# Raw Bass kernel: four Mamba layers software-pipelined over 16 token tiles, followed by layer norm, top-1 MoE and a second layer norm

A Trainium2 kernel in raw Bass, reviewed for correctness before it was run.

## The reference

~~~python
import numpy as np
import jax
import jax.numpy as jnp
def _softmax(x, axis=-1):
    return jax.nn.softmax(x, axis=axis)
def _gelu(x):
    return jax.nn.gelu(x, approximate=True)
def _silu(x):
    return jax.nn.silu(x)
def _sigmoid(x):
    return jax.nn.sigmoid(x)
def _layernorm(x, axis=-1, eps=1e-05):
    m = jnp.mean(x, axis=axis, keepdims=True)
    v = jnp.var(x, axis=axis, keepdims=True)
    return (x - m) / jnp.sqrt(v + eps)
def _scatter_add(tgt, idx, src, axis=0):
    return tgt.at[idx].add(src)
def _segment_sum(src, seg, n):
    return jax.ops.segment_sum(src, seg, n)
kernel_name = 'mk_seq_postln_d1_jaxref_r8_36794d'
def setup_inputs(seed: int=0):
    np.random.seed(seed)
    _w = jnp.asarray
    def _L0_attn_setup():
        import jax, jax.numpy as jnp
        import numpy as np
        N_LAYERS = 4
        D_MODEL = 128
        D_INNER = 256
        D_STATE = 16
        D_CONV = 4
        DT_RANK = 64
        BATCH = 2
        SEQLEN = 64
        def _silu(v):
            return v * jax.nn.sigmoid(v)
        def _causal_conv(u, w, b):
            up = jnp.pad(u, ((0, 0), (D_CONV - 1, 0), (0, 0)))
            k = w.T[:, None, :]
            out = jax.lax.conv_general_dilated(up, k, window_strides=(1,), padding='VALID', dimension_numbers=('NWC', 'WIO', 'NWC'), feature_group_count=D_INNER)
            return out + b
        def _mamba_layer(x, wi, cw, cb, wx, wdt, bdt, Alog, Dp, wo):
            xz = jnp.einsum('bld,ed->ble', x, wi)
            u, z = jnp.split(xz, 2, axis=-1)
            u = _silu(_causal_conv(u, cw, cb))
            x_dbl = jnp.einsum('bld,ed->ble', u, wx)
            dt = x_dbl[..., :DT_RANK]
            Bm = x_dbl[..., DT_RANK:DT_RANK + D_STATE]
            Cm = x_dbl[..., DT_RANK + D_STATE:]
            delta = jax.nn.softplus(jnp.einsum('blr,dr->bld', dt, wdt) + bdt)
            A = -jnp.exp(Alog)
            dA = jnp.exp(jnp.einsum('bld,dn->bldn', delta, A))
            dBu = jnp.einsum('bld,bln->bldn', delta * u, Bm)
            def step(h, inp):
                dA_t, dBu_t, C_t = inp
                h = dA_t * h + dBu_t
                y = jnp.einsum('bdn,bn->bd', h, C_t)
                return (h, y)
            h0 = jnp.zeros((x.shape[0], D_INNER, D_STATE), x.dtype)
            _, ys = jax.lax.scan(step, h0, (dA.transpose(1, 0, 2, 3), dBu.transpose(1, 0, 2, 3), Cm.transpose(1, 0, 2)))
            y = ys.transpose(1, 0, 2) + u * Dp
            y = y * _silu(z)
            return jnp.einsum('bld,ed->ble', y, wo)
        key = jax.random.key(seed)
        ks = jax.random.split(key, 8)
        s = 0.02
        x = jax.random.normal(ks[0], (BATCH, SEQLEN, D_MODEL), jnp.float32)
        in_proj_w = jax.random.normal(ks[1], (N_LAYERS, 2 * D_INNER, D_MODEL), jnp.float32) * s
        conv_w = jax.random.normal(ks[2], (N_LAYERS, D_INNER, D_CONV), jnp.float32) * 0.1
        conv_b = jnp.zeros((N_LAYERS, D_INNER), jnp.float32)
        x_proj_w = jax.random.normal(ks[3], (N_LAYERS, DT_RANK + 2 * D_STATE, D_INNER), jnp.float32) * s
        dt_proj_w = jax.random.normal(ks[4], (N_LAYERS, D_INNER, DT_RANK), jnp.float32) * DT_RANK ** (-0.5)
        dt = jnp.exp(jax.random.uniform(ks[5], (N_LAYERS, D_INNER), jnp.float32) * (np.log(0.1) - np.log(0.001)) + np.log(0.001))
        dt_proj_b = jnp.log(jnp.expm1(dt))
        A_log = jnp.log(jnp.broadcast_to(jnp.arange(1, D_STATE + 1, dtype=jnp.float32), (N_LAYERS, D_INNER, D_STATE)))
        D = jnp.ones((N_LAYERS, D_INNER), jnp.float32)
        out_proj_w = jax.random.normal(ks[6], (N_LAYERS, D_MODEL, D_INNER), jnp.float32) * s
        return dict(x=x, in_proj_w=in_proj_w, conv_w=conv_w, conv_b=conv_b, x_proj_w=x_proj_w, dt_proj_w=dt_proj_w, dt_proj_b=dt_proj_b, A_log=A_log, D=D, out_proj_w=out_proj_w)
    _L0_attn_in = _L0_attn_setup()
    def _L0_ffn_setup():
        import jax, jax.numpy as jnp
        import numpy as np
        B, S, H, FFN, E = (2, 256, 128, 512, 8)
        key = jax.random.key(seed)
        k0, k1, k2, k3 = jax.random.split(key, 4)
        return {'hidden_states': jax.random.normal(k0, (B, S, H), dtype=jnp.float32), 'Wr': jax.random.normal(k1, (H, E), dtype=jnp.float32) * 0.02, 'br': jnp.zeros((E,), dtype=jnp.float32), 'W1': jax.random.normal(k2, (E, H, FFN), dtype=jnp.float32) * 0.02, 'W2': jax.random.normal(k3, (E, FFN, H), dtype=jnp.float32) * 0.02}
    _L0_ffn_in = _L0_ffn_setup()
    _d = {'L0_attn_x': _L0_attn_in['x'], 'L0_attn_in_proj_w': _L0_attn_in['in_proj_w'], 'L0_attn_conv_w': _L0_attn_in['conv_w'], 'L0_attn_conv_b': _L0_attn_in['conv_b'], 'L0_attn_x_proj_w': _L0_attn_in['x_proj_w'], 'L0_attn_dt_proj_w': _L0_attn_in['dt_proj_w'], 'L0_attn_dt_proj_b': _L0_attn_in['dt_proj_b'], 'L0_attn_A_log': _L0_attn_in['A_log'], 'L0_attn_D': _L0_attn_in['D'], 'L0_attn_out_proj_w': _L0_attn_in['out_proj_w'], 'L0_ffn_Wr': _L0_ffn_in['Wr'], 'L0_ffn_br': _L0_ffn_in['br'], 'L0_ffn_W1': _L0_ffn_in['W1'], 'L0_ffn_W2': _L0_ffn_in['W2']}
    _x0 = _d['L0_attn_x']
    _d['L0_attn_x'] = jax.random.normal(jax.random.fold_in(jax.random.key(seed), 1), (32, 256, 128), dtype=_x0.dtype)
    del _x0
    return _d
def reference(L0_attn_x, L0_attn_in_proj_w, L0_attn_conv_w, L0_attn_conv_b, L0_attn_x_proj_w, L0_attn_dt_proj_w, L0_attn_dt_proj_b, L0_attn_A_log, L0_attn_D, L0_attn_out_proj_w, L0_ffn_Wr, L0_ffn_br, L0_ffn_W1, L0_ffn_W2):
    def _L0_attn_ref(x, in_proj_w, conv_w, conv_b, x_proj_w, dt_proj_w, dt_proj_b, A_log, D, out_proj_w):
        import jax, jax.numpy as jnp
        import numpy as np
        N_LAYERS = 4
        D_MODEL = 128
        D_INNER = 256
        D_STATE = 16
        D_CONV = 4
        DT_RANK = 64
        BATCH = 2
        SEQLEN = 64
        def _silu(v):
            return v * jax.nn.sigmoid(v)
        def _causal_conv(u, w, b):
            up = jnp.pad(u, ((0, 0), (D_CONV - 1, 0), (0, 0)))
            k = w.T[:, None, :]
            out = jax.lax.conv_general_dilated(up, k, window_strides=(1,), padding='VALID', dimension_numbers=('NWC', 'WIO', 'NWC'), feature_group_count=D_INNER)
            return out + b
        def _mamba_layer(x, wi, cw, cb, wx, wdt, bdt, Alog, Dp, wo):
            xz = jnp.einsum('bld,ed->ble', x, wi)
            u, z = jnp.split(xz, 2, axis=-1)
            u = _silu(_causal_conv(u, cw, cb))
            x_dbl = jnp.einsum('bld,ed->ble', u, wx)
            dt = x_dbl[..., :DT_RANK]
            Bm = x_dbl[..., DT_RANK:DT_RANK + D_STATE]
            Cm = x_dbl[..., DT_RANK + D_STATE:]
            delta = jax.nn.softplus(jnp.einsum('blr,dr->bld', dt, wdt) + bdt)
            A = -jnp.exp(Alog)
            dA = jnp.exp(jnp.einsum('bld,dn->bldn', delta, A))
            dBu = jnp.einsum('bld,bln->bldn', delta * u, Bm)
            def step(h, inp):
                dA_t, dBu_t, C_t = inp
                h = dA_t * h + dBu_t
                y = jnp.einsum('bdn,bn->bd', h, C_t)
                return (h, y)
            h0 = jnp.zeros((x.shape[0], D_INNER, D_STATE), x.dtype)
            _, ys = jax.lax.scan(step, h0, (dA.transpose(1, 0, 2, 3), dBu.transpose(1, 0, 2, 3), Cm.transpose(1, 0, 2)))
            y = ys.transpose(1, 0, 2) + u * Dp
            y = y * _silu(z)
            return jnp.einsum('bld,ed->ble', y, wo)
        for i in range(N_LAYERS):
            x = _mamba_layer(x, in_proj_w[i], conv_w[i], conv_b[i], x_proj_w[i], dt_proj_w[i], dt_proj_b[i], A_log[i], D[i], out_proj_w[i])
        return x
    def _L0_ffn_ref(hidden_states, Wr, br, W1, W2):
        import jax, jax.numpy as jnp
        import numpy as np
        B, S, H, FFN, E = (2, 256, 128, 512, 8)
        b, s, h = hidden_states.shape
        x = hidden_states.reshape(-1, h)
        route = jax.nn.sigmoid(x @ Wr + br)
        max_prob = jnp.max(route, axis=1, keepdims=True)
        max_ind = jnp.argmax(route, axis=1)
        out = jnp.zeros_like(x)
        n_experts = Wr.shape[1]
        for e in range(n_experts):
            mask = (max_ind == e)[:, None].astype(x.dtype)
            y = jax.nn.gelu(x @ W1[e], approximate=False) @ W2[e]
            out = out + mask * y
        out = out * max_prob
        return out.reshape(b, s, h)
    x = L0_attn_x
    x = _layernorm(x + _L0_attn_ref(x, L0_attn_in_proj_w, L0_attn_conv_w, L0_attn_conv_b, L0_attn_x_proj_w, L0_attn_dt_proj_w, L0_attn_dt_proj_b, L0_attn_A_log, L0_attn_D, L0_attn_out_proj_w), axis=-1)
    x = _layernorm(x + _L0_ffn_ref(x, L0_ffn_Wr, L0_ffn_br, L0_ffn_W1, L0_ffn_W2), axis=-1)
    return x
_drawn_inputs = setup_inputs
def setup_inputs(seed=0):
    import zlib
    import numpy as np
    out = dict(_drawn_inputs(seed))
    spreads = {'L0_attn_conv_b': (0.0, 0.1), 'L0_attn_D': (1.0, 0.2), 'L0_ffn_br': (0.0, 0.273)}
    factors = {}
    for name, (base, spread) in spreads.items():
        noise = np.random.default_rng([zlib.crc32(name.encode()), seed]).standard_normal(out[name].shape)
        drawn = base * np.exp(spread * noise) if base else spread * noise
        out[name] = jnp.asarray(drawn.astype(out[name].dtype))
    for name, factor in factors.items():
        out[name] = (out[name] * factor).astype(out[name].dtype)
    return out
~~~

## The kernel

A first version; none has passed the check yet.

The kernel runs all 64 (tile, layer) steps as one pipeline. While step s scans its 16 states, the projections, convolution, gates and softplus of step s+1 run in the gaps. Two tiles alternate, so a layer's output is ready before the next layer of the same tile needs it. B and C rows are split into three bf16 parts and broadcast by a selector matmul, and the residual stays in SBUF. A second phase normalises each tile, routes it to one of eight experts with the FFN double-buffered, normalises again and stores.

~~~python
from contextlib import ExitStack
import numpy as np
import concourse.bass as bass
from concourse import mybir
ALU = mybir.AluOpType
ACT = mybir.ActivationFunctionType
F32 = mybir.dt.float32
BF16 = mybir.dt.bfloat16
AX_X = mybir.AxisListType.X
P = 128
LAYERS, D_MODEL, D_INNER, D_STATE, D_CONV, DT_RANK = 4, 128, 256, 16, 4, 64
SEQ = 256
T = 512
SPT = T // SEQ
BLK = T // P
HALVES = D_INNER // P
EXPERTS, FFN = 8, 512
FCH = FFN // P
EPS = 1e-5
STEPS_PER_PAIR = 2 * LAYERS
BC = 2 * D_STATE
PARTS = 3
SIGMOID_ONE = float(25 * np.log(2.0))
def layer_stack_moe(nc, x, w_in, w_bc, w_dt, w_delta, w_out, chan, a_log, sel, ident, w_r, b_r, w1, w2, out):
    tiles = x.shape[0] * x.shape[1] // T
    steps = tiles * LAYERS
    x_t = x.rearrange("s (b p) d -> (s b) p d", p=P).rearrange("(t b) p d -> t p b d", b=BLK)
    out_t = out.rearrange("s (b p) d -> (s b) p d", p=P).rearrange("(t b) p d -> t p b d", b=BLK)
    with ExitStack() as ctx:
        def sb(name, shape, dt=F32):
            return ctx.enter_context(nc.sbuf_tensor(name, shape, dt))
        def bank(name):
            return ctx.enter_context(nc.psum_tensor(name, [P, 512], F32))
        def sem(name):
            return ctx.enter_context(nc.semaphore(name))
        w_in_sb = sb("w_in_sb", [P, LAYERS, 2 * D_INNER])
        w_bc_sb = sb("w_bc_sb", [P, LAYERS, HALVES, PARTS * BC])
        w_dt_sb = sb("w_dt_sb", [P, LAYERS, HALVES, DT_RANK])
        w_delta_sb = sb("w_delta_sb", [DT_RANK, LAYERS, D_INNER])
        w_out_sb = sb("w_out_sb", [P, LAYERS, HALVES, D_MODEL])
        chan_sb = sb("chan_sb", [P, LAYERS, HALVES, D_CONV + 3])
        a_sb = sb("a_sb", [P, LAYERS * HALVES * D_STATE])
        a_exp = sb("a_exp", [P, LAYERS * HALVES * D_STATE])
        sel_sb = sb("sel_sb", [PARTS * BC, BC, P], BF16)
        ident_sb = sb("ident_sb", [P, P])
        w_r_sb = sb("w_r_sb", [P, EXPERTS])
        b_r_sb = sb("b_r_sb", [P, EXPERTS])
        w1_sb = sb("w1_sb", [P, EXPERTS, FFN])
        w2_sb = sb("w2_sb", [P, EXPERTS, FCH, D_MODEL])
        residual = sb("residual", [P, tiles * BLK, D_MODEL])
        x_stage = sb("x_stage", [P, 2, BLK, D_MODEL])
        layer_in = sb("layer_in", [P, 2, T])
        conv = sb("conv", [P, HALVES, T])
        u = sb("u", [P, 2, HALVES, T])
        z_gate = sb("z_gate", [P, 2, HALVES, T])
        bc_rest = sb("bc_rest", [PARTS * BC, T])
        bc_mid = sb("bc_mid", [PARTS * BC, T], BF16)
        bc_parts = sb("bc_parts", [PARTS * BC, 2, T], BF16)
        dt_rows = sb("dt_rows", [DT_RANK, T])
        sp_exp = sb("sp_exp", [P, HALVES, T])
        sp_relu = sb("sp_relu", [P, HALVES, T])
        delta = sb("delta", [P, 2, HALVES, T])
        du = sb("du", [P, 2, HALVES, T])
        dbu = sb("dbu", [P, 2, HALVES * T])
        h_state = sb("h_state", [P, 2, HALVES * T])
        c_bcast = sb("c_bcast", [P, 2, T])
        ch = sb("ch", [P, 2, HALVES, T])
        y_skip = sb("y_skip", [P, HALVES, T])
        gated = sb("gated", [P, HALVES, T])
        warm = sb("warm", [P, 1])
        ps_b, ps_c, ps_da0, ps_da1, ps_y0, ps_y1, ps_j0, ps_j1 = [bank(f"ps{i}") for i in range(8)]
        ps_da, ps_y = [ps_da0, ps_da1], [ps_y0, ps_y1]
        x1 = u
        x1_t = layer_in
        hid = sb("hid", [P, 2, FCH, T])
        moe = conv
        ln_stats = sb("ln_stats", [P, 2, BLK, 6])
        ln_mv = sb("ln_mv", [P, 2, BLK, 2])
        ln_rstd = sb("ln_rstd", [P, 2, BLK])
        var_eps = sb("var_eps", [P, 2, BLK])
        minus_half = sb("minus_half", [P, BLK])
        eps = sb("eps", [P, BLK])
        scratch = sb("scratch", [P, 1])
        lg = sb("lg", [P, BLK, EXPERTS])
        lg_max = sb("lg_max", [P, BLK])
        rank = sb("rank", [P, BLK, EXPERTS])
        prio = sb("prio", [P, BLK, EXPERTS])
        mask = sb("mask", [P, 2, BLK, EXPERTS])
        prob_t = sb("prob_t", [P, BLK])
        prob = sb("prob", [P, 2, BLK])
        names = ["w_loaded", "moe_loaded", "x_loaded0", "x_loaded1", "zeroed", "a_neg", "a_ready",
                 "in_mm", "out_mm", "u_mm", "z_mm", "bc_mm", "dt_mm", "delta_mm",
                 "b_ready", "c_ready", "y_mm",
                 "in_ready", "conv_init", "conv_tap", "conv_done",
                 "u_ready", "z_ready", "bc_hi", "bc_rest_s", "bc_mid_s", "bc_midrow", "bc_lo", "dt_ready",
                 "sp_abs", "sp_e", "sp_ln", "delta_ready", "du_ready",
                 "da_ready", "c_copied", "dbu_ready", "scanned", "ch_ready",
                 "y_taken", "gate_ready", "res_init", "res_done",
                 "st", "mv", "rs", "x1_ready", "xt_mm", "xt_ready", "lg_mm", "rt", "pr", "route_ready", "prob_ready", "var_s",
                 "hid_mm", "hid_ready", "ffn_mm", "ffn_taken", "moe_done", "fin", "st2", "mv2", "rs2", "o_ready", "stored0", "stored1"]
        S = {n: sem(n) for n in names}
        (w_loaded, moe_loaded, x_loaded0, x_loaded1, zeroed, a_neg, a_ready,
         in_mm, out_mm, u_mm, z_mm, bc_mm, dt_mm, delta_mm,
         b_ready, c_ready, y_mm,
         in_ready, conv_init, conv_tap, conv_done,
         u_ready, z_ready, bc_hi, bc_rest_s, bc_mid_s, bc_midrow, bc_lo, dt_ready,
         sp_abs, sp_e, sp_ln, delta_ready, du_ready,
         da_ready, c_copied, dbu_ready, scanned, ch_ready,
         y_taken, gate_ready, res_init, res_done,
         st, mv, rs, x1_ready, xt_mm, xt_ready, lg_mm, rt, pr, route_ready, prob_ready, var_s,
         hid_mm, hid_ready, ffn_mm, ffn_taken, moe_done, fin, st2, mv2, rs2, o_ready, stored0, stored1) = [S[n] for n in names]
        x_loaded, stored = [x_loaded0, x_loaded1], [stored0, stored1]
        WEIGHT_DMAS, MOE_DMAS = 10, 3
        def wait(eng, s, count):
            if isinstance(count, int) and count <= 0:
                return
            eng.wait_ge(s, count)
        def run_steps(eng, step):
            for s in range(2):
                step(s, s)
            loops = (steps - STEPS_PER_PAIR) // STEPS_PER_PAIR
            with eng.Fori(0, loops) as j:
                for k in range(2, 2 + STEPS_PER_PAIR):
                    step(j * STEPS_PER_PAIR + k, k % STEPS_PER_PAIR)
            for s in range(steps - 6, steps):
                step(s, s % STEPS_PER_PAIR)
        def tile_of(s, k):
            if isinstance(s, int):
                return (s // STEPS_PER_PAIR) * 2 + k % 2
            return (s - k) // (STEPS_PER_PAIR // 2) + k % 2
        def pair_of(s, k):
            return s // STEPS_PER_PAIR if isinstance(s, int) else (s - k) // STEPS_PER_PAIR
        block = ctx.enter_context(nc.Block())
        @block.sync
        def _(sp):
            for dst, src in ((ident_sb[:, :], ident), (w_in_sb[:, :, :], w_in), (chan_sb[:, :, :, :], chan),
                             (w_bc_sb[:, :, :, :], w_bc), (w_dt_sb[:, :, :, :], w_dt),
                             (w_delta_sb[:, :, :], w_delta), (a_sb[:, :], a_log), (sel_sb[:, :, :], sel),
                             (w_out_sb[:, :, :, :], w_out), (w_r_sb[:, :], w_r)):
                sp.dma_start(dst, src).then_inc(w_loaded, 16)
            for t in range(2):
                sp.dma_start(x_stage[:, t], x_t[t]).then_inc(x_loaded[t], 16)
            sp.dma_start(w1_sb[:, :, :], w1).then_inc(moe_loaded, 16)
            sp.dma_start(w2_sb[:, :, :, :], w2).then_inc(moe_loaded, 16)
            sp.dma_start(b_r_sb[:, :], b_r.rearrange("(a e) -> a e", a=1).to_broadcast([P, EXPERTS])).then_inc(moe_loaded, 16)
            with sp.Fori(1, tiles // 2) as j:
                for half in range(2):
                    copied = sp.snap(j * 2 + (half - 1))
                    sp.wait_ge(w_loaded, 16 * WEIGHT_DMAS)
                    sp.wait_ge(res_init, copied)
                    sp.dma_start(x_stage[:, half], x_t[bass.ds(j * 2 + half, 1)].rearrange("t p b d -> (t p) b d")
                                 ).then_inc(x_loaded[half], 16)
            with sp.Fori(0, tiles // 2) as j:
                for half in range(2):
                    made = sp.snap(j * 2 + (half + 1))
                    sp.wait_ge(w_loaded, 16 * WEIGHT_DMAS)
                    sp.wait_ge(o_ready, made)
                    sp.dma_start(out_t[bass.ds(j * 2 + half, 1)].rearrange("t p b d -> (t p) b d"),
                                 z_gate[:, half, 0, :].rearrange("p (b d) -> p b d", b=BLK)).then_inc(stored[half], 16)
            for half in range(2):
                sp.wait_ge(stored[half], 16 * (tiles // 2))
        @block.tensor
        def _(pe):
            def project_in(p, k):
                wait(pe, sp_abs, 4 * p)
                if k < 2:
                    pe.wait_ge(x_loaded[k % 2], pair_of(p, k) * 16 + 16)
                    for b in range(BLK):
                        last = pe.transpose(ps_j0[:, b * P:(b + 1) * P], x_stage[:, k % 2, b, :], ident_sb[:, :])
                    last.then_inc(in_mm, 1)
                else:
                    pe.wait_ge(gate_ready, p - 1)
                    for h in range(HALVES):
                        last = pe.matmul(ps_j0[:, :], w_out_sb[:, k // 2 - 1, h, :], gated[:, h, :],
                                         start=(h == 0), stop=(h == HALVES - 1))
                    last.then_inc(in_mm, 1)
            def project_out(s):
                pe.wait_ge(gate_ready, s + 1)
                pe.wait_ge(sp_abs, 4 * steps if isinstance(s, int) and s == steps - 1 else 4 * (s + 1) + 2)
                for b in range(BLK):
                    for h in range(HALVES):
                        last = pe.matmul(ps_j1[:, b * P:(b + 1) * P], gated[:, h, b * P:(b + 1) * P],
                                         w_out_sb[:, LAYERS - 1, h, :], start=(h == 0), stop=(h == HALVES - 1))
                last.then_inc(out_mm, 1)
            def half_in(p, k, dst, which, done):
                pe.matmul(dst[:, :], w_in_sb[:, k // 2, which * P:(which + 1) * P], layer_in[:, k % 2, :],
                          start=True, stop=True).then_inc(done, 1)
            def project_u(p, k):
                pe.wait_ge(in_ready, p + 1)
                wait(pe, sp_abs, 4 * p - 2)
                half_in(p, k, ps_j1, 0, u_mm)
                half_in(p, k, ps_j0, 1, u_mm)
            def project_z(p, k):
                pe.wait_ge(conv_done, 2 * p + 1)
                half_in(p, k, ps_j1, 2, z_mm)
                pe.wait_ge(conv_done, 2 * p + 2)
                half_in(p, k, ps_j0, 3, z_mm)
            def project_bc_dt(p, k):
                pe.wait_ge(u_ready, p + 1)
                pe.wait_ge(z_ready, 2 * p + 1)
                for h in range(HALVES):
                    last = pe.matmul(ps_j1[0:PARTS * BC, :], w_bc_sb[:, k // 2, h, :], u[:, k % 2, h, :],
                                     start=(h == 0), stop=(h == HALVES - 1))
                last.then_inc(bc_mm, 1)
                pe.wait_ge(z_ready, 2 * p + 2)
                for h in range(HALVES):
                    last = pe.matmul(ps_j0[0:DT_RANK, :], w_dt_sb[:, k // 2, h, :], u[:, k % 2, h, :],
                                     start=(h == 0), stop=(h == HALVES - 1))
                last.then_inc(dt_mm, 1)
            def project_delta(p, k):
                pe.wait_ge(dt_ready, p + 1)
                pe.wait_ge(bc_rest_s, p + 1)
                pe.matmul(ps_j1[:, :], w_delta_sb[:, k // 2, 0:P], dt_rows[:, :], start=True, stop=True).then_inc(delta_mm, 1)
                pe.matmul(ps_j0[:, :], w_delta_sb[:, k // 2, P:2 * P], dt_rows[:, :], start=True, stop=True).then_inc(delta_mm, 1)
            def broadcast(s, k, n):
                q = s * D_STATE + n
                if n == 0:
                    pe.wait_ge(bc_midrow, s + 1)
                    pe.wait_ge(bc_lo, s + 1)
                wait(pe, dbu_ready, q)
                pe.matmul(ps_b[:, :], sel_sb[:, n, :], bc_parts[:, k % 2, :], start=True, stop=True).then_inc(b_ready, 1)
                wait(pe, c_copied, q)
                pe.matmul(ps_c[:, :], sel_sb[:, D_STATE + n, :], bc_parts[:, k % 2, :], start=True, stop=True).then_inc(c_ready, 1)
            def sum_states(s, n):
                q = s * D_STATE + n
                pe.wait_ge(ch_ready, q + 1)
                if n == 0:
                    wait(pe, y_taken, s)
                for h in range(HALVES):
                    last = pe.matmul(ps_y[h][:, :], ident_sb[:, :], ch[:, q % 2 if isinstance(q, int) else n % 2, h, :],
                                     start=(n == 0), stop=(n == D_STATE - 1))
                last.then_inc(y_mm, 1)
            def step(s, k):
                k1 = (k + 1) % STEPS_PER_PAIR
                last_step = isinstance(s, int) and s == steps - 1
                for n in range(D_STATE):
                    broadcast(s, k, n)
                    if n == 4 and (k - 1) % STEPS_PER_PAIR >= STEPS_PER_PAIR - 2 and not (isinstance(s, int) and s == 0):
                        project_out(s - 1)
                    if not last_step:
                        if n == 4:
                            project_in(s + 1, k1)
                        if n == 5:
                            if (k - 1) % STEPS_PER_PAIR >= STEPS_PER_PAIR - 2 and not (isinstance(s, int) and s == 0):
                                pe.wait_ge(res_done, tile_of(s - 1, (k - 1) % STEPS_PER_PAIR) + 1)
                            project_u(s + 1, k1)
                        if n == 8:
                            project_z(s + 1, k1)
                        if n == 9:
                            project_bc_dt(s + 1, k1)
                        if n == 11:
                            project_delta(s + 1, k1)
                    if n >= 2:
                        sum_states(s, n - 2)
                sum_states(s, D_STATE - 2)
                sum_states(s, D_STATE - 1)
            pe.wait_ge(w_loaded, 16 * WEIGHT_DMAS)
            project_in(0, 0)
            project_u(0, 0)
            project_z(0, 0)
            project_bc_dt(0, 0)
            project_delta(0, 0)
            run_steps(pe, step)
            project_out(steps - 1)
            pe.wait_ge(moe_loaded, 16 * MOE_DMAS)
            pe.wait_ge(res_done, tiles)
            def prepare(t, half):
                pe.wait_ge(x1_ready, t + 1)
                wait(pe, xt_ready, t)
                for b in range(BLK):
                    last = pe.transpose(ps_b[:, b * P:(b + 1) * P], x1[:, half, 0, b * P:(b + 1) * P], ident_sb[:, :])
                last.then_inc(xt_mm, 1)
                pe.wait_ge(xt_ready, t + 1)
                wait(pe, route_ready, t)
                for b in range(BLK):
                    last = pe.matmul(ps_c[:, b * EXPERTS:(b + 1) * EXPERTS], x1_t[:, half, b * P:(b + 1) * P], w_r_sb[:, :],
                                     start=True, stop=True)
                last.then_inc(lg_mm, 1)
            hid_banks = [ps_da0, ps_da1, ps_y0, ps_y1]
            ffn_banks = [ps_j0, ps_j1]
            def up(t, half, e):
                c = t * EXPERTS + e
                for f in range(FCH):
                    wait(pe, hid_ready, (c - 1) * FCH + f + 1)
                    pe.matmul(hid_banks[f][:, :], w1_sb[:, e, f * P:(f + 1) * P], x1_t[:, half, :],
                              start=True, stop=True).then_inc(hid_mm, 1)
            def down(t, e):
                c = t * EXPERTS + e
                pe.wait_ge(hid_ready, (c + 1) * FCH)
                wait(pe, ffn_taken, c - 1)
                for b in range(BLK):
                    for f in range(FCH):
                        last = pe.matmul(ffn_banks[e % 2][:, b * P:(b + 1) * P], hid[:, e % 2, f, b * P:(b + 1) * P],
                                         w2_sb[:, e, f, :], start=(f == 0), stop=(f == FCH - 1))
                last.then_inc(ffn_mm, 1)
            def tile(t, half, ahead):
                up(t, half, 0)
                for e in range(EXPERTS):
                    if e + 1 < EXPERTS:
                        up(t, half, e + 1)
                    if e == 4 and ahead:
                        prepare(t + 1, 1 - half)
                    down(t, e)
            prepare(0, 0)
            tile(0, 0, True)
            tile(1, 1, True)
            with pe.Fori(1, tiles // 2 - 1) as j:
                tile(j * 2, 0, True)
                tile(j * 2 + 1, 1, True)
            tile(tiles - 2, 0, True)
            tile(tiles - 1, 1, False)
        @block.scalar
        def _(act):
            CONV_B, DELTA_B, SKIP = D_CONV, D_CONV + 1, D_CONV + 2
            def chan_of(k, h, c):
                return chan_sb[:, k // 2, h, c:c + 1]
            def take_in(p, k):
                act.wait_ge(in_mm, p + 1)
                act.copy(layer_in[:, k % 2, :], ps_j0[:, :]).then_inc(in_ready, 1)
                if k < 2:
                    act.copy(residual[:, bass.ds(tile_of(p, k) * BLK, BLK), :], x_stage[:, k % 2]
                             ).then_inc(res_init, 1)
            def start_conv(p, k):
                for h, bk in ((0, ps_j1), (1, ps_j0)):
                    act.wait_ge(u_mm, 2 * p + h + 1)
                    act.activation(conv[:, h, :], bk[:, :], ACT.Identity, bias=chan_of(k, h, CONV_B),
                                   scale=chan_of(k, h, D_CONV - 1)).then_inc(conv_init, 1)
            def silus(p, k):
                act.wait_ge(conv_done, 2 * p + 2)
                wait(act, y_taken, p - 1)
                act.activation(u[:, k % 2], conv[:, :, :], ACT.Silu).then_inc(u_ready, 1)
                wait(act, gate_ready, p - 1)
                for h, bk in ((0, ps_j1), (1, ps_j0)):
                    act.wait_ge(z_mm, 2 * p + h + 1)
                    act.activation(z_gate[:, k % 2, h, :], bk[:, :], ACT.Silu).then_inc(z_ready, 1)
            def split_high(p, k):
                act.wait_ge(bc_mm, p + 1)
                act.copy(bc_parts[:, k % 2, :], ps_j1[0:PARTS * BC, :]).then_inc(bc_hi, 1)
                act.wait_ge(dt_mm, p + 1)
                act.copy(dt_rows[:, :], ps_j0[0:DT_RANK, :]).then_inc(dt_ready, 1)
            def split_mid(p, k):
                act.wait_ge(bc_rest_s, p + 1)
                act.copy(bc_mid[:, :], bc_rest[:, :]).then_inc(bc_mid_s, 1)
                act.wait_ge(bc_mid_s, p + 1)
                act.copy(bc_parts[BC:2 * BC, k % 2, :], bc_mid[BC:2 * BC, :]).then_inc(bc_midrow, 1)
            def softplus(p, k):
                wait(act, delta_ready, p)
                for h, bk in ((0, ps_j1), (1, ps_j0)):
                    act.wait_ge(delta_mm, 2 * p + h + 1)
                    act.activation(sp_exp[:, h, :], bk[:, :], ACT.Abs, bias=chan_of(k, h, DELTA_B)).then_inc(sp_abs, 1)
                    act.activation(sp_relu[:, h, :], bk[:, :], ACT.Relu, bias=chan_of(k, h, DELTA_B)).then_inc(sp_abs, 1)
                act.activation(warm[:, :], ident_sb[:, 0:1], ACT.Ln, bias=1.0)
                act.wait_ge(sp_abs, 4 * (p + 1))
                act.activation(sp_exp[:, :, :], sp_exp[:, :, :], ACT.Exp, scale=-1.0).then_inc(sp_e, 1)
                act.wait_ge(sp_e, p + 1)
                act.activation(sp_exp[:, :, :], sp_exp[:, :, :], ACT.Ln, bias=1.0).then_inc(sp_ln, 1)
            def decay(s, k, n):
                q = s * D_STATE + n
                if n == 0:
                    act.wait_ge(delta_ready, s + 1)
                for h in range(HALVES):
                    wait(act, scanned, 2 * q - 1 + h)
                    col = (k // 2 * HALVES + h) * D_STATE + n
                    act.activation(ps_da[h][:, :].rearrange("p (s t) -> p s t", s=SPT)[:, :, 1:SEQ],
                                   delta[:, k % 2, h, :].rearrange("p (s t) -> p s t", s=SPT)[:, :, 1:SEQ],
                                   ACT.Exp, scale=a_sb[:, col:col + 1]).then_inc(da_ready, 1)
                wait(act, ch_ready, q - 1)
                act.wait_ge(c_ready, q + 1)
                act.copy(c_bcast[:, n % 2, :], ps_c[:, :]).then_inc(c_copied, 1)
            def step(s, k):
                k1 = (k + 1) % STEPS_PER_PAIR
                last_step = isinstance(s, int) and s == steps - 1
                for n in range(D_STATE):
                    decay(s, k, n)
                    if not last_step:
                        if n == 4:
                            take_in(s + 1, k1)
                        if n == 5:
                            start_conv(s + 1, k1)
                        if n == 8:
                            silus(s + 1, k1)
                        if n == 9:
                            split_high(s + 1, k1)
                        if n == 10:
                            split_mid(s + 1, k1)
                        if n == 11:
                            softplus(s + 1, k1)
            act.wait_ge(w_loaded, 16 * WEIGHT_DMAS)
            act.activation(a_exp[:, :], a_sb[:, :], ACT.Exp).then_inc(a_neg, 1)
            act.wait_ge(a_neg, 1)
            act.mul(a_sb[:, :], a_exp[:, :], -1.0).then_inc(a_ready, 1)
            take_in(0, 0)
            start_conv(0, 0)
            silus(0, 0)
            split_high(0, 0)
            split_mid(0, 0)
            softplus(0, 0)
            act.wait_ge(a_ready, 1)
            act.wait_ge(zeroed, 2)
            run_steps(act, step)
            hid_banks = [ps_da0, ps_da1, ps_y0, ps_y1]
            def prepare(t, half):
                act.wait_ge(xt_mm, t + 1)
                act.copy(x1_t[:, half, :], ps_b[:, :]).then_inc(xt_ready, 1)
                act.wait_ge(rt, 6 * t + 3)
                act.activation(prob_t[:, :], lg_max[:, :], ACT.Tanh, scale=0.5).then_inc(pr, 1)
            def gelu(t, e):
                c = t * EXPERTS + e
                wait(act, ffn_mm, c - 1)
                for f in range(FCH):
                    act.wait_ge(hid_mm, c * FCH + f + 1)
                    act.activation(hid[:, e % 2, f, :], hid_banks[f][:, :], ACT.Gelu).then_inc(hid_ready, 1)
            def tile(t, half, ahead):
                gelu(t, 0)
                for e in range(EXPERTS):
                    if e + 1 < EXPERTS:
                        gelu(t, e + 1)
                    if e == 4 and ahead:
                        prepare(t + 1, 1 - half)
            prepare(0, 0)
            tile(0, 0, True)
            tile(1, 1, True)
            with act.Fori(1, tiles // 2 - 1) as j:
                tile(j * 2, 0, True)
                tile(j * 2 + 1, 1, True)
            tile(tiles - 2, 0, True)
            tile(tiles - 1, 1, False)
        @block.vector
        def _(dve):
            SKIP = D_CONV + 2
            def conv_taps(p, k, shift, h):
                bk = (ps_j1, ps_j0)[h]
                src = bk[:, :].rearrange("p (s t) -> p s t", s=SPT)[:, :, 0:SEQ - shift]
                acc = conv[:, h, :].rearrange("p (s t) -> p s t", s=SPT)[:, :, shift:SEQ]
                if shift == 1:
                    dve.wait_ge(conv_init, 2 * p + h + 1)
                else:
                    dve.wait_ge(conv_tap, 4 * p + 2 * (shift - 2) + h + 1)
                tap = dve.scalar_tensor_tensor(acc, src, chan_sb[:, k // 2, h, D_CONV - 1 - shift:D_CONV - shift], acc,
                                               ALU.mult, ALU.add)
                if shift < D_CONV - 1:
                    tap.then_inc(conv_tap, 1)
                else:
                    tap.then_inc(conv_done, 1)
            def split_rest(p, k):
                dve.wait_ge(bc_hi, p + 1)
                wait(dve, bc_mid_s, p)
                dve.tensor_tensor(bc_rest[:, :], ps_j1[0:PARTS * BC, :], bc_parts[:, k % 2, :], ALU.subtract
                                  ).then_inc(bc_rest_s, 1)
            def split_low(p, k):
                dve.wait_ge(bc_mid_s, p + 1)
                dve.tensor_tensor(bc_parts[2 * BC:3 * BC, k % 2, :], bc_rest[2 * BC:3 * BC, :], bc_mid[2 * BC:3 * BC, :],
                                  ALU.subtract).then_inc(bc_lo, 1)
            def take_y(s, k):
                dve.wait_ge(y_mm, (s + 1) * D_STATE)
                wait(dve, gate_ready, s)
                for h in range(HALVES):
                    last = dve.scalar_tensor_tensor(y_skip[:, h, :], u[:, k % 2, h, :], chan_sb[:, k // 2, h, SKIP:SKIP + 1],
                                                    ps_y[h][:, :], ALU.mult, ALU.add)
                last.then_inc(y_taken, 1)
            def add_residual(s, k):
                t = tile_of(s, k)
                dve.wait_ge(out_mm, t + 1)
                dve.wait_ge(res_init, t + 1)
                rows = residual[:, bass.ds(t * BLK, BLK), :]
                dve.tensor_tensor(rows, ps_j1[:, :].rearrange("p (b d) -> p b d", b=BLK), rows, ALU.add).then_inc(res_done, 1)
            def inputs(s, k, n):
                q = s * D_STATE + n
                if n == 0:
                    dve.wait_ge(du_ready, s + 1)
                dve.wait_ge(b_ready, q + 1)
                wait(dve, scanned, 2 * (q - 1))
                dve.tensor_tensor(dbu[:, n % 2, :].rearrange("p (h t) -> p h t", h=HALVES), du[:, k % 2],
                                  ps_b[:, :].unsqueeze(1).to_broadcast([P, HALVES, T]), ALU.mult).then_inc(dbu_ready, 1)
            def scan(s, n):
                q = s * D_STATE + n
                dve.wait_ge(dbu_ready, q + 1)
                wait(dve, ch_ready, q - 1)
                for h in range(HALVES):
                    dve.wait_ge(da_ready, 2 * q + h + 1)
                    dve.tensor_tensor_scan(h_state[:, n % 2, h * T:(h + 1) * T], ps_da[h][:, :],
                                           dbu[:, n % 2, h * T:(h + 1) * T], 0.0, ALU.mult, ALU.add).then_inc(scanned, 1)
            def step(s, k):
                k1 = (k + 1) % STEPS_PER_PAIR
                km = (k - 1) % STEPS_PER_PAIR
                first_step = isinstance(s, int) and s == 0
                last_step = isinstance(s, int) and s == steps - 1
                inputs(s, k, 0)
                for n in range(D_STATE):
                    if n + 1 < D_STATE:
                        inputs(s, k, n + 1)
                    scan(s, n)
                    if n == 1 and not first_step:
                        take_y(s - 1, km)
                    if n == 4 and km >= STEPS_PER_PAIR - 2 and not first_step:
                        add_residual(s - 1, km)
                    if not last_step:
                        if n in (5, 6, 7):
                            for h in range(HALVES):
                                conv_taps(s + 1, k1, n - 4, h)
                        if n == 9:
                            split_rest(s + 1, k1)
                        if n == 11:
                            split_low(s + 1, k1)
            dve.memset(ps_da0[:, :], 0.0).then_inc(zeroed, 1)
            dve.memset(ps_da1[:, :], 0.0).then_inc(zeroed, 1)
            dve.wait_ge(w_loaded, 16 * WEIGHT_DMAS)
            for shift in (1, 2, 3):
                for h in range(HALVES):
                    conv_taps(0, 0, shift, h)
            split_rest(0, 0)
            split_low(0, 0)
            run_steps(dve, step)
            take_y(steps - 1, STEPS_PER_PAIR - 1)
            add_residual(steps - 1, STEPS_PER_PAIR - 1)
            ffn_banks = [ps_j0, ps_j1]
            def blocks(ap):
                return ap.rearrange("p (b d) -> p b d", b=BLK)
            def norm_in(t, half):
                for b in range(BLK):
                    last = dve.bn_stats(ln_stats[:, 0, b, :], residual[:, bass.ds(t * BLK + b, 1), :].rearrange("p a d -> p (a d)"))
                last.then_inc(st, 1)
                dve.wait_ge(st, t + 1)
                dve.memset(scratch[:, :], 0.0)
                for b in range(BLK):
                    last = dve.bn_aggr(ln_mv[:, 0, b, :], ln_stats[:, 0, b, :])
                last.then_inc(mv, 1)
                dve.wait_ge(rs, t + 1)
                for b in range(BLK):
                    last = dve.tensor_scalar(x1[:, half, 0, b * P:(b + 1) * P],
                                             residual[:, bass.ds(t * BLK + b, 1), :].rearrange("p a d -> p (a d)"),
                                             ln_mv[:, 0, b, 0:1], ln_rstd[:, 0, b:b + 1], ALU.subtract, ALU.mult)
                last.then_inc(x1_ready, 1)
            def route(t, half):
                dve.wait_ge(lg_mm, t + 1)
                dve.tensor_tensor(lg[:, :, :], ps_c[:, 0:BLK * EXPERTS].rearrange("p (b e) -> p b e", b=BLK),
                                  b_r_sb[:, :].unsqueeze(1).to_broadcast([P, BLK, EXPERTS]), ALU.add).then_inc(rt, 1)
                dve.wait_ge(rt, 6 * t + 1)
                dve.tensor_scalar(lg[:, :, :], lg[:, :, :], SIGMOID_ONE, None, ALU.min).then_inc(rt, 1)
                dve.wait_ge(rt, 6 * t + 2)
                wait(dve, pr, t)
                dve.tensor_reduce(lg_max[:, :], lg[:, :, :], AX_X, ALU.max).then_inc(rt, 1)
                dve.wait_ge(rt, 6 * t + 3)
                dve.tensor_tensor(rank[:, :, :], lg[:, :, :], lg_max[:, :].unsqueeze(2).to_broadcast([P, BLK, EXPERTS]),
                                  ALU.is_equal).then_inc(rt, 1)
                dve.wait_ge(rt, 6 * t + 4)
                dve.tensor_tensor(rank[:, :, :], rank[:, :, :], prio[:, :, :], ALU.mult).then_inc(rt, 1)
                dve.wait_ge(rt, 6 * t + 5)
                dve.tensor_reduce(prob[:, half, :], rank[:, :, :], AX_X, ALU.max).then_inc(rt, 1)
                dve.wait_ge(rt, 6 * t + 6)
                dve.tensor_tensor(mask[:, half], rank[:, :, :], prob[:, half, :].unsqueeze(2).to_broadcast([P, BLK, EXPERTS]),
                                  ALU.is_equal).then_inc(route_ready, 1)
                dve.wait_ge(route_ready, t + 1)
                dve.wait_ge(pr, t + 1)
                dve.tensor_scalar(prob[:, half, :], prob_t[:, :], 0.5, 0.5, ALU.mult, ALU.add).then_inc(prob_ready, 1)
            def combine(t, half, e):
                c = t * EXPERTS + e
                dve.wait_ge(ffn_mm, c + 1)
                wait(dve, ffn_taken, c)
                for b in range(BLK):
                    cols = slice(b * P, (b + 1) * P)
                    m = mask[:, half, b, e:e + 1]
                    if e == 0:
                        last = dve.tensor_scalar(moe[:, 0, cols], ffn_banks[e % 2][:, cols], m, None, ALU.mult)
                    else:
                        last = dve.scalar_tensor_tensor(moe[:, 0, cols], ffn_banks[e % 2][:, cols], m, moe[:, 0, cols],
                                                        ALU.mult, ALU.add)
                last.then_inc(ffn_taken, 1)
            def finish(t, half):
                dve.wait_ge(ffn_taken, (t + 1) * EXPERTS)
                dve.wait_ge(prob_ready, t + 1)
                for b in range(BLK):
                    cols = slice(b * P, (b + 1) * P)
                    last = dve.scalar_tensor_tensor(moe[:, 1, cols], moe[:, 0, cols], prob[:, half, b:b + 1],
                                                    x1[:, half, 0, cols], ALU.mult, ALU.add)
                last.then_inc(fin, 1)
                dve.wait_ge(fin, t + 1)
                for b in range(BLK):
                    last = dve.bn_stats(ln_stats[:, 1, b, :], moe[:, 1, b * P:(b + 1) * P])
                last.then_inc(st2, 1)
                dve.wait_ge(st2, t + 1)
                dve.memset(scratch[:, :], 0.0)
                for b in range(BLK):
                    last = dve.bn_aggr(ln_mv[:, 1, b, :], ln_stats[:, 1, b, :])
                last.then_inc(mv2, 1)
                dve.wait_ge(rs2, t + 1)
                wait(dve, stored[half], 8 * (t - half))
                for b in range(BLK):
                    cols = slice(b * P, (b + 1) * P)
                    last = dve.tensor_scalar(z_gate[:, half, 0, cols], moe[:, 1, cols], ln_mv[:, 1, b, 0:1],
                                             ln_rstd[:, 1, b:b + 1], ALU.subtract, ALU.mult)
                last.then_inc(o_ready, 1)
            def tile(t, half, ahead):
                for e in range(EXPERTS):
                    if e == 2 and ahead:
                        norm_in(t + 1, 1 - half)
                    combine(t, half, e)
                    if e == 5 and ahead:
                        route(t + 1, 1 - half)
                finish(t, half)
            dve.wait_ge(moe_loaded, 16 * MOE_DMAS)
            dve.wait_ge(res_done, tiles)
            for e in range(EXPERTS):
                last = dve.memset(prio[:, :, e:e + 1], float(EXPERTS - e))
            last.then_inc(zeroed, 1)
            dve.wait_ge(zeroed, 3)
            norm_in(0, 0)
            route(0, 0)
            tile(0, 0, True)
            tile(1, 1, True)
            with dve.Fori(1, tiles // 2 - 1) as j:
                tile(j * 2, 0, True)
                tile(j * 2 + 1, 1, True)
            tile(tiles - 2, 0, True)
            tile(tiles - 1, 1, False)
        @block.gpsimd
        def _(pool):
            def make_delta(p, k):
                pool.wait_ge(sp_ln, p + 1)
                pool.tensor_tensor(delta[:, k % 2], sp_relu[:, :, :], sp_exp[:, :, :], ALU.add).then_inc(delta_ready, 1)
            def make_du(p, k):
                pool.wait_ge(delta_ready, p + 1)
                pool.wait_ge(u_ready, p + 1)
                pool.tensor_tensor(du[:, k % 2], delta[:, k % 2], u[:, k % 2], ALU.mult).then_inc(du_ready, 1)
            def gate(s, k):
                pool.wait_ge(y_taken, s + 1)
                pool.wait_ge(z_ready, 2 * (s + 1))
                if (k - 1) % STEPS_PER_PAIR < STEPS_PER_PAIR - 2:
                    wait(pool, in_mm, s + 2 if not (isinstance(s, int) and s == 0) else 0)
                else:
                    wait(pool, out_mm, tile_of(s - 1, (k - 1) % STEPS_PER_PAIR) + 1 if not (isinstance(s, int) and s == 0) else 0)
                pool.tensor_tensor(gated[:, :, :], y_skip[:, :, :], z_gate[:, k % 2], ALU.mult).then_inc(gate_ready, 1)
            def weigh(s, n):
                q = s * D_STATE + n
                pool.wait_ge(scanned, 2 * (q + 1))
                pool.wait_ge(c_copied, q + 1)
                wait(pool, y_mm, q - 1)
                pool.tensor_tensor(ch[:, n % 2], h_state[:, n % 2, :].rearrange("p (h t) -> p h t", h=HALVES),
                                   c_bcast[:, n % 2, :].unsqueeze(1).to_broadcast([P, HALVES, T]), ALU.mult
                                   ).then_inc(ch_ready, 1)
            def step(s, k):
                k1 = (k + 1) % STEPS_PER_PAIR
                for n in range(D_STATE):
                    weigh(s, n)
                    if n == 2 and not (isinstance(s, int) and s == 0):
                        gate(s - 1, (k - 1) % STEPS_PER_PAIR)
                    if not (isinstance(s, int) and s == steps - 1):
                        if n == 12:
                            make_delta(s + 1, k1)
                        if n == 13:
                            make_du(s + 1, k1)
            make_delta(0, 0)
            make_du(0, 0)
            run_steps(pool, step)
            gate(steps - 1, STEPS_PER_PAIR - 1)
            def rstd(which, t, have, done, nth):
                pool.wait_ge(have, t + 1)
                pool.tensor_tensor(var_eps[:, which, :], ln_mv[:, which, :, 1], eps[:, :], ALU.add).then_inc(var_s, 1)
                pool.wait_ge(var_s, nth)
                pool.tensor_tensor(ln_rstd[:, which, :], var_eps[:, which, :], minus_half[:, :], ALU.pow).then_inc(done, 1)
            pool.memset(minus_half[:, :], -0.5)
            pool.memset(eps[:, :], EPS).then_inc(var_s, 1)
            pool.wait_ge(var_s, 1)
            rstd(0, 0, mv, rs, 2)
            with pool.Fori(0, tiles - 1) as t:
                rstd(0, t + 1, mv, rs, 2 * t + 3)
                rstd(1, t, mv2, rs2, 2 * t + 4)
            rstd(1, tiles - 1, mv2, rs2, 2 * tiles + 1)
def build(nc, args):
    layer_stack_moe(nc, *args)
def kernel(**inputs):
    import concourse.bacc as _bacc
    from concourse import mybir as _mybir
    from concourse.bass_utils import run_bass_kernel_spmd as _run
    a = {k.replace("L0_attn_", "").replace("L0_ffn_", ""): np.asarray(v) for k, v in inputs.items()}
    def by_channel(v):
        return v.reshape(LAYERS, HALVES, P, -1).transpose(2, 0, 1, 3)
    xp = a["x_proj_w"].transpose(0, 2, 1).reshape(LAYERS, HALVES, P, -1).transpose(2, 0, 1, 3)
    arrays = {
        "x": a["x"],
        "w_in": a["in_proj_w"].transpose(2, 0, 1),
        "w_bc": np.concatenate([xp[..., DT_RANK:]] * PARTS, axis=-1),
        "w_dt": xp[..., :DT_RANK],
        "w_delta": a["dt_proj_w"].transpose(2, 0, 1),
        "w_out": a["out_proj_w"].transpose(0, 2, 1).reshape(LAYERS, HALVES, P, D_MODEL).transpose(2, 0, 1, 3),
        "chan": np.concatenate([by_channel(a["conv_w"]), by_channel(a["conv_b"]), by_channel(a["dt_proj_b"]),
                                by_channel(a["D"])], axis=-1),
        "a_log": by_channel(a["A_log"]).reshape(P, -1),
        "sel": np.tile(np.eye(BC, dtype=np.float32), (PARTS, 1))[:, :, None].repeat(P, 2).astype(_mybir.dt.np(BF16)),
        "ident": np.eye(P, dtype=np.float32),
        "w_r": a["Wr"],
        "b_r": a["br"],
        "w1": a["W1"].transpose(1, 0, 2),
        "w2": a["W2"].reshape(EXPERTS, FCH, P, D_MODEL).transpose(2, 0, 1, 3),
    }
    nc = _bacc.Bacc("TRN2", target_bir_lowering=False, num_devices=1)
    feed, args = {}, []
    for name, v in arrays.items():
        v = np.ascontiguousarray(v)
        feed[f"in_{name}"] = v
        args.append(nc.dram_tensor(f"in_{name}", v.shape, _mybir.dt.from_np(v.dtype), kind="ExternalInput").ap())
    args.append(nc.dram_tensor("out", a["x"].shape, F32, kind="ExternalOutput").ap())
    build(nc, args)
    r = _run(nc, [feed], core_ids=[0])
    return r.results[0]["out"]
~~~

## The check

The check is the build for the chip, then a run in the instruction-level simulator with its race detector on. The run must end, and the outputs must be finite and agree with the reference within bounds. The ways it can end:

A. it passes
B. a data race: two accesses to the same memory (SBUF, PSUM or DRAM) that nothing orders, a PSUM bank conflict among them
C. a semaphore race: a wait that different increments can meet, or an increment or clear that is not ordered with a wait and can change what the wait sees
D. deadlock or hang: instructions wait on each other for ever, whether the build finds the cycle, the simulator stops, or the run times out
E. NaN or inf turns up in an output or on the way
F. wrong values: finite, but they differ from the reference by more than the check allows
G. a read of memory that was never written or still holds another tile's data, or an access out of bounds
H. the build refuses the kernel: no space, an operand or instruction that the hardware rules do not allow, or a check of the builder such as low-precision accumulation
I. the chip stops the program with an error

## The review, before the run

**Loop coverage.** `run_steps` runs s = 0,1, then 7×8 trips (2..57), then 58..63, which is 64 steps. `tile_of` and `pair_of` agree in their int and expression forms, including k = 8,9 wrapping to 0,1. `project_out` runs 14 times in the loop, once in step 63 and once after it. That makes 16, matching `res_done, tiles`.

**ps_j0 / ps_j1, the most reused banks.**
- ps_j1 passes u, z, bc, delta. The guards are `sp_abs, 4 * p - 2`, `conv_done, 2 * p + 1`, `z_ready, 2 * p + 1` and `bc_rest_s, p + 1`.
- ps_j0 passes input, u, z, dt, delta. The guards are `sp_abs, 4 * p`, `in_ready`, `conv_done, 2 * p + 2`, `z_ready, 2 * p + 2` and `dt_ready`.
- The ACT and DVE reads of one bank are ordered by `conv_init` and `bc_hi`.
- `project_out(s-1)` waits for 4s+2, so half 0 of softplus(s) has left ps_j1. `project_u` then waits for `res_done`.
- `project_out(63)` has no direct wait on `add_residual(62)`. It waits for gate 64, which follows `take_y(63)`, later in DVE order than that read.

**State loop.** With q = 16s+n:
- dbu is reused after `scanned` ≥ 2(q-1).
- ps_da is reused after 2q-1+h.
- h_state and c_bcast are reused after `ch_ready` ≥ q-1.
- ch is reused after `y_mm` ≥ q-1.
- ps_b and ps_c are reused after `dbu_ready` and `c_copied` ≥ q.

Column 0 of each sequence in ps_da is zeroed once, and `[:, :, 1:SEQ]` never writes it, so the scan resets at each sequence.

**gated, u, z_gate, y_skip.** `gate(s)` waits for `in_mm` ≥ s+2, or for `out_mm` after a last layer. That is the true reader of the previous contents. `silus(p)` waits for `y_taken` and `gate_ready` ≥ p-1.

**Deadlock, phase 1.** At n=4 PE waits for `gate(s-1)`. That needs `weigh(s,2)`, hence B(3), which is already issued, and Y(0), issued at n=2. At n=8 `project_z` needs the taps after `scan(7)`, which sit behind `inputs(8)`. B(8) precedes `project_z`. The n = 5, 9 and 11 insertions resolve the same way.

**Deadlock, phase 2.** ACT `prepare(t+1)` blocks on `rt`, produced after `combine(5)`. PE can still finish `up(6)` and `down(5)`, because of the gelus both need only gelu(5), which ACT issued first. No cycle results.

**Counts.** `rt` rises 6 per tile. `var_s` runs 1, 2, 2t+3, 2t+4, 33. `stored[half]` ≥ 8(t-half) equals 16 per earlier pair. w_loaded takes 10 DMAs and moe_loaded 3, each waited for in full. x_stage is reloaded only after `res_init`, so each x_loaded semaphore has one DMA in flight.

**Aliases.** `x1 = u`, `x1_t = layer_in`, `moe = conv` and z_gate as output stage are all written after `res_done` 16 or a later dependent event. All phase 1 readers precede that.

**PSUM groups.** Groups sharing a bank run one after another, each closed before the next start. As the Trainium skill's PSUM page says, a start clears the bank's bits but not its data, so finished columns survive.

**Space.** The tensors sum to about 211.8 kB per partition. The Trainium skill's SBUF page gives about 208 KiB usable, which is 212,992 B. It fits with roughly 1 kB to spare. All eight PSUM banks are used, with 67 semaphores.

**Layouts and numerics.** Tap index `D_CONV - 1 - shift`, the B/C selector columns, the `a_log` columns and the weight transposes all match the reference. Softplus is relu + ln(1+exp(-|x|)), which is finite. The priority trick picks the first maximum. A routing flip needs a logit gap near 1e-6, which is unlikely over 8192 tokens.

**Least trusted.** The SBUF margin, and builder acceptance of details such as `"t p b d -> (t p) b d"` on a one-element dynamic slice and `ALU.pow` on GpSimd.

Chances: A 63%, B 8%, C 3%, D 6%, E 1%, F 6%, G 3%, H 9%, I 1%.

Forecast: A

## The result

The version passed the check.

## Why

The run passed, and no earlier try or ablation is shown. The reasons below are read from the code, and every broken variant named is not run.

**ps_j1 and ps_j0.** Each bank carries four or five values per step, and every overwrite waits for the last reader.
- `wait(pe, sp_abs, 4 * p - 2)` is met once half 0 of softplus(p-1) has been read from ps_j1, since each step adds four `sp_abs`.
- Delta overwrites the B/C rows only after `pe.wait_ge(bc_rest_s, p + 1)`, the DVE's last read of them. Waiting for `bc_hi` alone would let PE write while `split_rest` reads.

**The residual detour.** At n = 4 PE puts `project_out(s - 1)` into ps_j1, and at n = 5 it waits for `res_done` before `project_u`.
- The position matters. At n = 4 the DVE runs `inputs(s, k, 5)`, then `scan(s, 4)`, then `add_residual`.
- `inputs` 5 needs B(5), which PE issues at the top of its n = 5, before the wait.
- If the wait stood at n = 4, PE would hold B(5) behind a wait that B(5) must satisfy, and both engines would stop.

**y between steps.** `sum_states(s, 0)` waits for `y_taken` ≥ s so that ps_y is free.
- The DVE order is `inputs` 2, `scan` 1, `take_y(s - 1)`. PE issues B(2) and then, through `if n >= 2`, state 0's sum.
- With a lag of one, the sum would precede B(2). PE would wait for `take_y`, and the DVE would wait ahead of it for B(2).

**gated.** It is a single buffer. `gate(s)` waits for `in_mm` ≥ s+2, so `project_in(s+1)`, the reader of gate(s-1)'s output, is done. After a last layer the reader is `project_out`, and the code switches to `out_mm`. Neither branch serves alone: step 63 has no `project_in(64)`, so an `in_mm` count of 65 would never be reached, and `out_mm` does not count the reads by `project_in`.

**Scan reset.** ps_da is zeroed once, and `decay` writes only `[:, :, 1:SEQ]`. Column 0 of each sequence keeps decay 0, so one scan over 512 columns restarts at column 256. Writing column 0 would carry the first sequence's state into the second and give wrong values.

**B and C precision.** `w_bc` repeats the 32 rows three times. Rows 0–31 of `bc_parts` keep the high part, rows 32–63 receive the middle part and rows 64–95 the low part, each computed on its own partitions. `broadcast` waits for both `bc_midrow` and `bc_lo`. `split_rest` reads all 96 high rows before ACT overwrites the middle ones, because `bc_mid_s` follows `bc_rest_s`.

**MoE phase.** ACT runs gelu(5), then `prepare(t+1)`, which waits for `rt`, and only then gelu(6). The DVE runs `route` after `combine` of expert 5. That combine needs `down` 5, which waits for no gelu after gelu(5). After `combine` 6 instead, `route` would need gelu(6), which stands behind ACT's wait for `rt`, and the phase would hang.

**Routing.** `SIGMOID_ONE` caps logits at a value where the sigmoid already rounds to 1 in float32, and `prio` breaks ties towards the lowest index, as argmax does.

**Space.** The declared tensors add to 211,784 bytes per partition, and the build accepted them.

The pass does not show how near the error bound the outputs came, nor how many router choices were near ties.

## On a chip

The Trainium skill's "ScalarE: Activation LUTs" gives Exp a 400-ULP budget with 165 ULP measured over [1,2). No chip run is shown, and nothing shown says how closely the simulator models those tables. Speed is also open.

## The review in hindsight

The forecast was right. Its most useful part was following some of the inserted pieces back to the instruction they need. Examples are "B(8) precedes `project_z`" and, for the MoE phase, "both need only gelu(5), which ACT issued first". The indirect guard on ps_j1 for `project_out(63)` was also traced correctly, through gate 64 and `take_y(63)`.

Coverage has gaps. One heading names y_skip, but no line under it orders y_skip: `wait(dve, gate_ready, s)` in `take_y` does that. The ps_y reuse through `wait(pe, y_taken, s)` and the three-part hand-off in `bc_parts` are not discussed. "The n = 5, 9 and 11 insertions resolve the same way" was stated without working them out, although the `res_done` wait at n = 5 is safe by a single position.

The routing estimate, "a logit gap near 1e-6, which is unlikely over 8192 tokens", has no calculation behind it. The pass does not confirm the figure.

## What to carry to other kernels

In a hand-synchronised pipeline, write each engine's order around every inserted wait and check that the instruction it needs is issued before the wait on every engine along the chain. A position one iteration earlier or later can turn a safe wait into a cycle. For a single buffer with different readers on different steps, check that the guard cannot be met before the reader of that step has finished, and that its count is reached at all. Where one fill must survive many rewrites, as with a zeroed reset column, check that no later write covers it.
